# A change to a kernel

A Trainium2 kernel in raw Bass. Each change is traced through the code before it is run; then its result is given, and at the end why.

## The kernel

This version passes the check below. Parts that the changes do not touch are left out, as marked.

~~~python
import concourse.bass as bass
from concourse import mybir
from contextlib import ExitStack
def gps_layer(nc, x, src, dst, w_self0, w_neigh0, b0, w_self1, w_neigh1, b1,
              wq, wk, wv, wo, bo, router_w, w1, w2, gate_up, down, gate_w, out):
    f32, f32r, f16, b16 = mybir.dt.float32, mybir.dt.float32r, mybir.dt.float16, mybir.dt.bfloat16
    i32, u32 = mybir.dt.int32, mybir.dt.uint32
    ALU, ACT, AX = mybir.AluOpType, mybir.ActivationFunctionType, mybir.AxisListType
    N, D = x.shape
    E = src.shape[0]
    T = 128
    NT = -(-N // T)
    LAST = N - (NT - 1) * T
    EVEN = LAST // 16 * 16
    R = lambda i: T if i < NT - 1 else LAST
    KF = D // 128
    HW = D // 2
    HK = KF // 2
    TP, TQ = 628, 640
    TH = TP // 2
# ... lines 21 to 23 left out
    X = router_w.shape[1]
    XP = X + 2
    B, BS = 224, 256
# ... lines 27 to 31 left out
    assert SLOTC * 112 == SLOTS
    EVENC = E // 128
    NC = -(-E // 128)
    EDGES = E - EVENC * 128
    BINS = 2 * NT
    GE = 512
    GC = GE // 128
    NP = -(-NC // 16) * 16
    CU = (NP * 128 + BINS * (GE - 1)) // GE
    LC = CU * GC
    PU = KF
    PC = -(-NC // PU)
    GBUF, IL = 3, 2
# ... lines 45 to 50 stand in the diff
    V, K, Q, O = halves(wv), halves(wk), halves(wq), halves(wo)
    N0, S0, N1, S1 = halves(w_neigh0), halves(w_self0), halves(w_neigh1), halves(w_self1)
    G, U, Dn = halves(gate), halves(up), halves(down)
    STREAM = [V[0], V[1], K[0], K[1], Q[0], Q[1], O[0], O[1], N0[0], N0[1], S0[0], S0[1],
              N1[0], S1[0], N1[1], S1[1], G[0], U[0], G[1], U[1], Dn[0]]
    (J_V, J_K, J_Q, J_O, J_L0, J_L1, J_GU, J_D, J_X) = (0, 2, 4, 6, 8, 12, 16, 20, 21)
    w1v = w1.rearrange("e (k p) n -> p e k n", p=128)
    w2v = w2.rearrange("e (k p) n -> p e k n", p=128)
    RING = 4
    WARM = 13
    units = [("xt", 0)]
    for i in range(NT):
        units += [("v", 0, i)] + ([("xt", i + 1)] if i + 1 < NT else [])
# ... lines 64 to 76 left out
    units += [("at", n) for n in range(HK, KF)]
    mains = [(name, h, i) for name in ("o", "g0") for h in range(2) for i in range(NT)]
# ... lines 79 to 81 left out
    for m, key in enumerate(mains):
# ... lines 83 to 85 left out
            u += 1
    assert u == CU
    units += mixed
    counts_behind = {key: [k[1] for k in mixed[n + 1:mixed.index(mains[m + 1]) if m + 1 < len(mains) else None]]
# ... lines 90 to 100 stand in the diff
        units += [("gt", h * HK + n) for n in range(HK) if h or n >= GEARLY] + ([("pos",)] if h == 0 else [])
        units += [("up", h * HK + n) for n in range(HK)]
    units += [("sd", 0, 0)] + [("xe", s, f) for s in range(BC) for f in range(2)]
    units += [("sd", 0, i) for i in range(1, NT)]
    U0 = len(units)
    place = {key: n for n, key in enumerate(units)}
# ... lines 107 to 112 left out
    assert BU * RING == len(block_units)
    place.update({key: U0 + n for n, key in enumerate(block_units)})
    place.update({("sd", 1, i): U0 + i for i in range(NT)})
    slot = lambda key: place[key] % RING
    use = lambda key: place[key] // RING
    last_unit = {J_V: ("v", 0, NT - 1), J_V + 1: ("v", 1, NT - 1), J_GU: ("gt", HK - 1), J_GU + 1: ("up", HK - 1),
# ... lines 119 to 125 stand in the diff
    attn_d = nc.dram_tensor("attn_out", (N, D), f32, kind="Internal").ap()
    xn2_d = nc.dram_tensor("xn2_rows", (N, D), f32, kind="Internal").ap()
    slot_d = nc.dram_tensor("token_of_slot", (SLOTS, 1), u32, kind="Internal").ap()
    y_d = nc.dram_tensor("expert_rows", (SLOTS, D), f32, kind="Internal").ap()
    y_b = y_d.rearrange("(j r) f -> r j f", r=B)
    block_rows = lambda s: slice(s * 128, s * 128 + BROWS[s])
    y_block = lambda j, s, f0, f1: y_b[block_rows(s), bass.ds(j, 1), f0:f1].rearrange("p c f -> p (c f)")
    tile = lambda i: slice(i * T, i * T + R(i))
# ... lines 134 to 142 left out
    with ctx:
        sem = lambda name: ctx.enter_context(nc.semaphore(name))
        BASE = (nc.sbuf_base + 31) // 32 * 32
        def at(name, offset, shape, dt):
            return nc.alloc_sbuf_tensor_at(name, shape, dt, offset=BASE + offset)
# ... lines 148 to 152 left out
        R2 = R1 + R1S
        PAIR = 2 * KF * TQ * 4
        assert NT * 128 == TQ
        RC = R2 + PAIR
        CS = (NT * TP * 4 + 31) // 32 * 32
        RCS = 2 * CS
        RG = RC + RCS
        RGS = NT * D * 4
        o_misc = RG + RGS
# ... lines 162 to 166 left out
        x1 = at("x1", R1, [T, NT, D], f32)
        part = at("part", R1 + R1S // 2, [T, NT, D], f32)
# ... lines 169 to 171 left out
        TAIL = R2 + RGS
# ... lines 173 to 181 left out
        t2_hi = at("t2_hi", R2, [128, KF, TQ], f32r)
        t2_lo = at("t2_lo", R2 + PAIR // 2, [128, KF, TQ], f32r)
        n_hi = at("n_hi", R2 + HK * TQ * 4, [T, HK, NT, 128], f32r)
        n_lo = at("n_lo", R2 + PAIR // 2 + HK * TQ * 4, [T, HK, NT, 128], f32r)
# ... lines 186 to 193 left out
        c_f = at("c_f", RC, [T, NT, TP], f32)
        c_lo = at("c_lo", RC, [T, NT, TP], f32r)
        c_hi = at("c_hi", RC + CS, [T, NT, TP], f32r)
        v_tok = at("v_tok", RG, [T, NT, D], f32)
        at_hi = at("at_hi", RG, [128, KF, TQ], f32r)
        g_hi = at("g_hi", RG, [T, NT, HW], f32r)
        g_lo = at("g_lo", RG + RGS // 2, [T, NT, HW], f32r)
# ... lines 201 to 206 left out
        off = [R2]
        def following(name, shape, dt, size):
            t = at(name, off[0], shape, dt)
            off[0] += (shape[1] * (shape[2] if len(shape) > 2 else 1) * size + 31) // 32 * 32
            return t
# ... lines 212 to 241 left out
        off = [RC + RGS]
# ... lines 243 to 245 left out
        iota_n = following("iota_n", [128, TH, IL], f16, 2)
# ... lines 247 to 252 left out
        off = [RC + CS]
        dst_oh = [following(f"dst_oh{b}", [128, GC // IL * TH, IL], f16, 2) for b in range(GBUF)]
        bin_at = following("bin_at", [1, CU], i32, 4)
        assert off[0] <= RC + RGS
        off = [TAIL + 2 * HW * 4]
        src_oh = [following(f"src_oh{b}", [128, GC, 128], f16, 2) for b in range(GBUF)]
        assert off[0] <= TAIL + 2 * TP * 4 + KF * 512
        LIST = RC - (LC * 4 + 31) // 32 * 32
        list_f = at("list_f", LIST, [128, LC], f32)
        assert LIST >= TAIL + 2 * TP * 4 + KF * 512 + HK * TP * 4
        PA, PB_ = PC * 128 * 2, PC * LC * 2
        by_place = [at(f"by_place{b}", RC + b * (PA + PB_), [128, PC // IL * 128, IL], b16) for b in range(2)]
        by_column = [at("by_column0", RC + PA, [128, PC // IL * LC, IL], b16),
# ... lines 266 to 276 stand in the diff
        col = following("col", [T, 8], f32, 4)
        ve = col[:, 0:1]
        sq = col[:, 1:2]
# ... lines 280 to 291 stand in the diff
        tri = following("tri", [T, 128], f16, 2)
        ones16 = following("ones16", [T, T], f16, 2)
        tok_id = following("tok_id", [T, NT], u32, 4)
        slots = following("slots", [T, 2, NT], u32, 4)
# ... lines 296 to 299 left out
        assert BASE + off[0] <= nc.sbuf_usable_end, (BASE + off[0], nc.sbuf_usable_end)
        off = [o_route]
        lgT = following("lgT", [2 * XP, TP], f32, 4)
# ... lines 303 to 317 left out
        assert off[0] <= RG + RGS, (off[0], RG + RGS)
        ps = [ctx.enter_context(nc.psum_tensor(f"ps{n}", [128, 2, 512], f32)) for n in range(RING)]
        PS = lambda key: ps[slot(key)]
        PB = lambda key: ps[slot(key)][:, 0, :]
# ... lines 322 to 327 stand in the diff
        free = [sem(f"psum_free{n}") for n in range(RING)]
        w_loaded = [sem(f"w_loaded{n}") for n in range(2)]
        hi_done = sem("hi_done")
        lo_done = sem("lo_done")
        x_loaded = [sem(f"x_loaded{i}") for i in range(NT)]
        idx_loaded, b0_loaded = sem("idx_loaded"), sem("b0_loaded")
# ... lines 334 to 340 left out
        c_ready = sem("c_ready")
        ch_done = sem("ch_done")
        cl_done = sem("cl_done")
        hi_out = sem("hi_out")
        lo_out = sem("lo_out")
        pads_set = sem("pads_set")
        v_done = sem("v_done")
        k_max, k_expd, kt_done, ctx_done = sem("k_max"), sem("k_expd"), sem("kt_done"), sem("ctx_done")
        q_sub, q_expd, q_done, qt_done = sem("q_sub"), sem("q_expd"), sem("q_done"), sem("qt_done")
        bias_loaded = sem("bias_loaded")
# ... lines 351 to 356 stand in the diff
        t2_padded, route_set, slots_ready, table_ready = sem("t2_padded"), sem("route_set"), sem("slots_ready"), sem("table_ready")
        zero_stored, ids_stored, cols_loaded, xn2_stored = sem("zero_stored"), sem("ids_stored"), sem("cols_loaded"), sem("xn2_stored")
        idx_ready, xg_loaded = sem("idx_ready"), sem("xg_loaded")
        gate_done, prod_done = sem("gate_done"), sem("prod_done")
# ... lines 361 to 373 left out
        nth = {key: n + 1 for n, key in enumerate(results)}
# ... lines 375 to 380 left out
        def _(sp):
            def load_x(i):
                for p0, p1 in row_pieces(i):
                    sp.dma_start(x_s[p0:p1, i, :], x[i * T + p0:i * T + p1, :]).then_inc(x_loaded[i], 16)
            def load_first(s):
                sp.dma_start(w_raw[s][:, :, :], STREAM[0][:, s * HK:(s + 1) * HK, :]).then_inc(w_loaded[s], 16)
# ... lines 387 to 391 left out
            for to, of in ((src_i, src), (dst_i, dst)):
                sp.dma_start(to[:, 0:EVENC], of[0:EVENC * 128].rearrange("(p c) -> p c", c=EVENC)).then_inc(idx_loaded, 16)
# ... lines 394 to 397 left out
            sp.dma_start(b0_s[:, :], b0.rearrange("(k p) -> p k", p=128),
                         allow_slow_non_contiguous=True).then_inc(b0_loaded, 16)
            def load(job, view):
                for s in range(2):
                    sp.wait_ge(lo_done, 2 * (job - 1) + s + 1)
                    sp.dma_start(w_raw[s][:, :, :], view[:, s * HK:(s + 1) * HK, :]).then_inc(w_loaded[s], 16)
            for job in range(1, J_X):
                if job == J_O + 2:
                    sp.wait_ge(ready[slot(("at", KF - 1))], use(("at", KF - 1)) + 1)
# ... lines 407 to 413 stand in the diff
                        sp.dma_start(to, of).then_inc(x1_loaded, 16)
                    sp.dma_start(rw_raw[:, :, 0:X], router_w.rearrange("(k p) e -> p k e", p=128)).then_inc(rw_loaded, 16)
                    sp.dma_start(rw_raw[:, :, X:X + 1], gate_w.rearrange("(k p) e -> p k e", p=128),
                                 allow_slow_non_contiguous=True).then_inc(rw_loaded, 16)
                if job == J_GU + 1:
                    sp.wait_ge(ln_done, 2 * NT)
                    for of, to in in_pieces(part, xn2_d):
                        sp.dma_start(to, of).then_inc(xn2_stored, 16)
                load(job, STREAM[job])
            sp.wait_ge(table_ready, 1)
            blocks = sp.value_load(table[0:1, 1, 0:1], min_val=1, max_val=MAXB - 1)
            with sp.Fori(0, blocks) as j:
                expert = sp.value_load(table[0:1, 0, bass.ds(j, 1)], min_val=0, max_val=X - 1)
                for i in range(4):
                    for s in range(2):
                        sp.wait_ge(lo_done, j * 8 + (2 * (J_X + i - 1) + s + 1))
                        view = (w1v if i < 2 else w2v)[:, bass.ds(expert, 1), s * HK:(s + 1) * HK,
                                                       (i % 2) * HW:(i % 2 + 1) * HW]
                        sp.dma_start(w_raw[s][:, :, :], view.rearrange("p e k n -> p (e k) n")).then_inc(w_loaded[s], 16)
            for s in range(2):
                sp.wait_ge(lo_done, blocks * 8 + (2 * (J_X - 1) + s + 1))
                sp.dma_start(w_raw[s][:, :, :], Dn[1][:, s * HK:(s + 1) * HK, :]).then_inc(w_loaded[s], 16)
            for i in range(NT):
                for h in range(2):
                    sp.wait_ge(out_ready, 2 * i + h + 1)
                    cols_h = slice(h * HW, (h + 1) * HW)
                    for p0, p1 in row_pieces(i):
                        sp.dma_start(out[i * T + p0:i * T + p1, cols_h], x1[p0:p1, i, cols_h]).then_inc(out_stored, 16)
            sp.wait_ge(out_stored, 16 * 2 * (NT + 1))
# ... lines 443 to 532 left out
        def _(act):
            copy = nc.scalar.copy
            def wait_unit(key, base=None):
                act.wait_ge(ready[slot(key)], use(key) + 1 if base is None else base * BU + (use(key) + 1))
            def split_hi(job, base=None, quarters=(0, 1)):
                b = job % 2
                shift = (lambda v, per: v) if base is None else (lambda v, per: base * per + v)
                if job >= 2:
                    wait_unit(last_unit[job - 2], base)
                for s in quarters:
                    act.wait_ge(w_loaded[s], shift(16 * (job + 1), 64))
                    copy(w_hi[b][:, s * HK:(s + 1) * HK, :], w_raw[s][:, :, :]).then_inc(hi_done, 1)
            def hi_of(key, out_ap, in_ap, base=None):
                wait_unit(key, base)
                copy(out_ap, in_ap).then_inc(hi_out, 1)
# ... lines 548 to 594 left out
            for m in range(KF + KLAG - 1):
                if m < KF:
# ... lines 597 to 600 left out
                    nc.scalar.activation(k_exp[:, m % 2, 0:TH], PS(("k", m))[:, 0, 0:TH], ACT.Exp,
                                         bias=k_nm[:, m % 2:m % 2 + 1], accum_out=k_sum[:, m, 0:1])
                    nc.scalar.activation(k_exp[:, m % 2, TH:N], PS(("k", m))[:, 1, 0:LASTH], ACT.Exp,
                                         bias=k_nm[:, m % 2:m % 2 + 1], accum_out=k_sum[:, m, 1:2])
# ... lines 605 to 612 left out
            for m in range(2 * NT + QLAG):
# ... lines 614 to 619 left out
                if m >= QLAG:
# ... lines 621 to 627 left out
                    nc.scalar.drain().then_inc(free[slot(("qt", n))], 1)
# ... lines 629 to 635 left out
            def source_one_hots(g):
# ... lines 637 to 639 left out
                for c in range(GC):
                    nc.scalar.activation(src_oh[b][:, c, :], iota_c[:, 0:128, 0], ACT.Abs,
                                         bias=src_f[:, g * GC + c:g * GC + c + 1]).then_inc(src_abs, 1)
                act.wait_ge(src_abs, (g + 1) * GC)
                nc.scalar.activation(src_oh[b][:, :, :], src_oh[b][:, :, :], ACT.Relu, bias=1.0, scale=-1.0).then_inc(src_ready, 1)
            def attention_store(h, i):
                n = h * NT + i
                act.wait_ge(o_copied, n + 1)
                for p0, p1 in row_pieces(i):
                    act.dma_start(attn_d[i * T + p0:i * T + p1, h * HW:(h + 1) * HW],
                                  o_s[p0:p1, n % 2, :]).then_inc(o_stored[n % 2], 16)
            columns = lambda ap: ap.rearrange("p (n t) -> p n t", t=128)
            def neighbour_hi(h, i):
                key = ("g0", h, i)
                if h == 0:
                    hi_of(key, g_hi[0:R(i), i, :], PS(key)[0:R(i), 0, :])
                else:
                    hi_of(key, n_hi[0:R(i), :, i, :], columns(PS(key)[0:R(i), 0, :]))
            act.wait_ge(ready[slot(("at", KF - 1))], use(("at", KF - 1)) + 1)
            for g in range(GBUF):
                source_one_hots(g)
            for key in mains:
                (attention_store if key[0] == "o" else neighbour_hi)(*key[1:])
                if key[2] in SPLIT_AT:
                    split_hi(next_job(key), quarters=(SPLIT_AT[key[2]],))
                for u in counts_behind[key]:
# ... lines 666 to 683 stand in the diff
                    hi_of(("g1", h, i), g_hi[0:R(i), i, :], PS(("g1", h, i))[0:R(i), 0, :])
                split_hi(J_L1 + 2 * h + 2)
            act.wait_ge(rw_loaded, 32)
            copy(rw_hi[:, :, :], rw_raw[:, :, :]).then_inc(rwh_done, 1)
            def normal_hi_2(i):
                wait_unit(("x2t", i))
                for f in range(2):
                    copy(t2_hi[:, f * HK:(f + 1) * HK, tile(i)],
                         PS(("x2t", i))[:, f, 0:HK * R(i)].rearrange("p (k t) -> p k t", t=R(i))).then_inc(hi_out, 1)
# ... lines 693 to 702 left out
            copy(lgT[:, :].rearrange("p (c n) -> p c n", c=2), PS(("lg",))[0:2 * XP, :, 0:TH]).then_inc(lgT_done, 1)
            act.wait_ge(lgT_done, 1)
            nc.scalar.drain().then_inc(free[slot(("lg",))], 1)
            def gate(n):
# ... lines 707 to 715 left out
                nc.scalar.drain().then_inc(free[slot(key)], 1)
# ... lines 717 to 773 left out
        def _(dve):
            V_ = nc.vector
            def split_lo(job, base=None, quarters=(0, 1)):
                b = job % 2
                for s in quarters:
                    done = 2 * job + s + 1
                    dve.wait_ge(hi_done, done if base is None else base * 8 + done)
                    k = slice(s * HK, (s + 1) * HK)
                    V_.tensor_tensor(w_lo[b][:, k, :], w_raw[s][:, :, :], as32(w_hi[b][:, k, :]),
                                     ALU.subtract).then_inc(lo_done, 1)
            def lo_of(key, out_ap, in_ap, hi_ap, base=None):
                dve.wait_ge(hi_out, nth[key] if base is None else base * BR + nth[key])
                V_.tensor_tensor(out_ap, in_ap, as32(hi_ap), ALU.subtract).then_inc(lo_out, 1)
                dve.wait_ge(lo_out, nth[key] if base is None else base * BR + nth[key])
                dve.sem_inc(free[slot(key)], 1)
            def wait_unit(key, base=None):
                dve.wait_ge(ready[slot(key)], use(key) + 1 if base is None else base * BU + (use(key) + 1))
# ... lines 791 to 1017 left out
            for m in range(2 * NT + QLAG):
                if m < 2 * NT:
# ... lines 1020 to 1034 left out
                    V_.scalar_tensor_tensor(heads(q_b), heads(q_b), float(DH) ** -0.5,
                                            wide(q_sum[0:rows, :]), ALU.mult, ALU.mult).then_inc(q_done, 1)
# ... lines 1037 to 1045 left out
            dve.wait_ge(ready[slot(("at", KF - 1))], use(("at", KF - 1)) + 1)
# ... lines 1047 to 1051 left out
            def attention_out(h, i):
                key, n = ("o", h, i), h * NT + i
                wait_unit(key)
                if n >= 2:
                    dve.wait_ge(o_stored[n % 2], 16 * sum(len(row_pieces(b % NT)) for b in range(n % 2, n, 2)))
                V_.tensor_tensor(o_s[0:R(i), n % 2, :], PS(key)[0:R(i), 0, :], bias_o[0:R(i), 0, h * HW:(h + 1) * HW],
                                 ALU.add).then_inc(o_copied, 1)
                V_.drain().then_inc(free[slot(key)], 1)
            columns = lambda ap: ap.rearrange("p (n t) -> p n t", t=128)
# ... lines 1061 to 1067 left out
            def add_counts(u, at_bin):
# ... lines 1069 to 1071 left out
                V_.drain().then_inc(free[slot(key)], 1)
            def load_bins(us):
                if not us:
                    return ()
                return nc.values_load_multi_w_load_instructions(
                    bin_at[0:1, us[0]:us[-1] + 1], engines=(mybir.EngineType.DVE,), min_val=0, max_val=(BINS - 1) * TH)[1]
            dve.wait_ge(bin_at_ready, 1)
            dve.wait_ge(c_cleared, 1)
            for key in mains:
                bins_at = load_bins(counts_behind[key])
                (attention_out if key[0] == "o" else neighbour_lo)(*key[1:])
                for u, at_bin in zip(counts_behind[key], bins_at):
                    add_counts(u, at_bin)
                    if u + GBUF < CU:
# ... lines 1086 to 1117 stand in the diff
                    dve.wait_ge(hi_out, nth[("x2t", i, f)])
                    V_.tensor_tensor(t2_lo[at_], PS(("x2t", i))[:, f, 0:HK * R(i)].rearrange("p (k t) -> p k t", t=R(i)),
                                     as32(t2_hi[at_]), ALU.subtract).then_inc(lo_out, 1)
                V_.drain().then_inc(free[slot(("x2t", i))], 1)
            for h in range(2):
                split_lo(J_L1 + 2 * h + 1)
# ... lines 1124 to 1139 stand in the diff
                            V_.tensor_tensor(rw_lo[:, :, :], rw_raw[:, :, :], as32(rw_hi[:, :, :]),
                                             ALU.subtract).then_inc(rwl_done, 1)
                        V_.drain()
                        moments(x1[0:R(i), i, :], R(i))
# ... lines 1144 to 1147 left out
            ex = lambda ap: ap.unsqueeze(2).to_broadcast([T, NT, X])
            ti = lambda ap: ap.unsqueeze(1).to_broadcast([T, NT, X])
# ... lines 1150 to 1157 left out
            V_.drain().then_inc(free[slot(("lt",))], 1)
            V_.reduce_max(r1[:, :], lg[:, :, 0:X], axis=AX.X)
            V_.drain()
            V_.tensor_tensor(pr[:, :, :], lg[:, :, 0:X], ex(r1[:, :]), ALU.subtract).then_inc(lg_sub, 1)
# ... lines 1162 to 1184 left out
            V_.tensor_tensor(mm[:, :, :], m1[:, :, :], m2[:, :, :], ALU.add).then_inc(m_ready, 1)
            def shared_lo(h):
                for n in range(h * HK, (h + 1) * HK):
# ... lines 1188 to 1190 left out
                    V_.tensor_tensor(moving(key), moving(key), gate_s[:, n % HK, :].rearrange("p (c n) -> p c n", c=2),
                                     ALU.mult).then_inc(prod_done, 1)
# ... lines 1193 to 1277 left out
        def _(pe):
            mat = nc.tensor.matmul
            def claim(key, base=None):
                if base is not None:
                    pe.wait_ge(free[slot(key)], base * BU + use(key))
                elif use(key) > 0:
                    pe.wait_ge(free[slot(key)], use(key))
            def passes(out_ap, left, right, start, stop):
                (lh, ll), (rh, rl) = left, right
                mat(out_ap, lh, rh, start=start, stop=False)
                mat(out_ap, lh, rl, start=False, stop=False)
                return mat(out_ap, ll, rh, start=False, stop=stop)
# ... lines 1290 to 1292 left out
            def by_tokens(key, out_ap, operand, job, tokens, start=True, stop=True, arrives=None):
                wh, wl = w_hi[job % 2], w_lo[job % 2]
                for k in range(KF):
                    if arrives and arrives(k) is not None:
                        pe.wait_ge(lo_out, arrives(k))
                    last = passes(out_ap, [t[:, k, tokens] for t in operand], (wh[:, k, :], wl[:, k, :]),
                                  start and k == 0, stop and k == KF - 1)
                return last
            def by_features(key, n, operand, job, stop=True, banks=(0, 1)):
                wh, wl = w_hi[job % 2], w_lo[job % 2]
                for c in banks:
                    for k in range(KF):
                        w_cols = slice(n % HK * 128, (n % HK + 1) * 128)
                        last = passes(PS(key)[:, c, 0:TH], (wh[:, k, w_cols], wl[:, k, w_cols]),
                                      [t[:, k, c * TH:(c + 1) * TH] for t in operand], k == 0, stop and k == KF - 1)
                return last
            XT, T2, AT, SH, HE = (xt_hi, xt_lo), (t2_hi, t2_lo), (at_hi, at_lo), (s_hi, s_lo), (he_hi, he_lo)
            def transposes(key, source, count, width, ins, base=None):
                claim(key, base)
                for a in range(count):
                    last = nc.tensor.transpose(PB(key)[:, a * width:(a + 1) * width], source(a), ident[0:ins, 0:ins])
                last.then_inc(ready[slot(key)], 1)
            def values(h, i):
# ... lines 1316 to 1318 left out
                for k in range(KF):
# ... lines 1320 to 1322 left out
                    last = passes(PB(key)[0:R(i), :], [t[:, k, tile(i)] for t in XT],
# ... lines 1324 to 1327 left out
            def across(key, source, i):
                claim(key)
                for k in range(KF):
                    last = nc.tensor.transpose(PS(key)[:, k // HK, k % HK * R(i):(k % HK + 1) * R(i)],
# ... lines 1332 to 1342 left out
            def permute(u):
# ... lines 1344 to 1346 left out
                of = chunks_of(u)
                for n, c in enumerate(of):
                    rows = 128 if c < EVENC else EDGES
                    last = mat(PB(key)[:, 0:LC], by_place[u % 2][0:rows, n // IL * 128:(n // IL + 1) * 128, n % IL],
# ... lines 1351 to 1353 left out
            def count(u):
# ... lines 1355 to 1359 left out
                for c in range(GC):
                    q, in_q = c // IL, c % IL
                    last = mat(PB(key)[:, 0:TH], src_oh[b][:, c, :], dst_oh[b][:, q * TH:(q + 1) * TH, in_q],
# ... lines 1363 to 1374 left out
            def context(c):
# ... lines 1376 to 1380 left out
                for p in range(HK):
                    m = c * HK + p
                    for i in range(NT):
                        last = mat(PS(key)[:, 0, p * 128:(p + 1) * 128], k_tok[0:R(i), i, m * 128:(m + 1) * 128],
                                   v_tok[0:R(i), i, m * 128:(m + 1) * 128], start=i == 0, stop=i == NT - 1)
                last.then_inc(ready[slot(key)], 1)
            def keys_back(m):
# ... lines 1388 to 1390 left out
                for i in range(NT):
                    last = nc.tensor.transpose(PS(key)[0:R(i), i // 4, i % 4 * 128:(i % 4 + 1) * 128],
                                               k_exp[:, m % 2, tile(i)], ident[:, :])
                last.then_inc(ready[slot(key)], 1)
            for m in range(KF + KLAG - 1):
                if m < KF:
# ... lines 1397 to 1402 left out
                    by_features(key, m, XT, J_K + m // HK).then_inc(ready[slot(key)], 1)
# ... lines 1404 to 1406 left out
            def attend(n):
# ... lines 1408 to 1411 left out
                for c in range(2):
                    last = mat(PS(key)[:, c, 0:TH], ctx_s[:, n, :], q_t[n // HK][:, n % HK, c * TH:(c + 1) * TH], start=True, stop=True)
                last.then_inc(ready[slot(key)], 1)
            for m in range(2 * NT + QLAG):
                if m < 2 * NT:
# ... lines 1417 to 1420 left out
                    by_tokens(key, PS(key)[0:R(m % NT), 0, :], XT, J_Q + m // NT, tile(m % NT)).then_inc(ready[slot(key)], 1)
# ... lines 1422 to 1434 left out
            def attention_out(h, i):
# ... lines 1436 to 1439 left out
                by_tokens(key, PS(key)[0:R(i), 0, :], AT, J_O + h, tile(i),
                          arrives=(lambda k: nth[("at", k)]) if h == i == 0 else None).then_inc(ready[slot(key)], 1)
            def neighbours(h, i):
                key = ("g0", h, i)
                if i == 0:
                    weights(J_L0 + h)
                claim(key)
                by_tokens(key, PS(key)[0:R(i), 0, :], XT, J_L0 + h, tile(i)).then_inc(ready[slot(key)], 1)
            for key in mixed:
                if key[0] == "cnt":
                    count(key[1])
                elif key[0] == "o":
                    attention_out(*key[1:])
# ... lines 1453 to 1473 stand in the diff
            key = ("deg",)
# ... lines 1475 to 1485 stand in the diff
                itself(n)
                aggregate(n)
            def normal_across(i):
                key = ("x2t", i)
                pe.wait_ge(ln_done, NT + i + 1)
                claim(key)
                for k in range(KF):
                    last = nc.tensor.transpose(PS(key)[:, k // HK, k % HK * R(i):(k % HK + 1) * R(i)],
                                               part[0:R(i), i, k * 128:(k + 1) * 128], ident[0:R(i), 0:R(i)])
                last.then_inc(ready[slot(key)], 1)
            for h in range(2):
                job = J_L1 + 2 * h
                weights(job)
                for i in range(NT):
                    key = ("g1", h, i)
                    claim(key)
                    by_tokens(key, PS(key)[0:R(i), 0, :], T2, job, tile(i),
                              arrives=(lambda k: nth[("h", k)]) if h == i == 0 else None).then_inc(ready[slot(key)], 1)
                weights(job + 1)
# ... lines 1505 to 1515 stand in the diff
            assert TH <= (NT - 2) * T
            weights(J_GU)
            def gates(n, c):
                if c == 0:
                    claim(("gt", n))
                last = by_features(("gt", n), n, T2, J_GU, banks=(c,))
                if c == 1:
                    last.then_inc(ready[slot(("gt", n))], 1)
            def logits(c):
                for k in range(KF):
                    of_half = slice(c * TH, (c + 1) * TH)
                    mat(PS(("lg",))[0:2 * XP, c, 0:TH], rw[:, k, :], t2_hi[:, k, of_half], start=k == 0, stop=False)
                    last = mat(PS(("lg",))[0:XP, c, 0:TH], rw_hi[:, k, :], t2_lo[:, k, of_half], start=False, stop=k == KF - 1)
                return last
            pe.wait_ge(lo_out, nth[("x2t", NT - 3, 1)])
# ... lines 1531 to 1537 left out
            pe.wait_ge(lo_out, nth[("x2t", NT - 1, 1)])
            logits(1).then_inc(ready[slot(("lg",))], 1)
# ... lines 1540 to 1544 left out
            for i in range(NT):
                last = nc.tensor.transpose(PS(key)[0:R(i), 0, i * 2 * XP:(i + 1) * 2 * XP], lgT[:, tile(i)],
                                           ident[0:2 * XP, 0:2 * XP])
            last.then_inc(ready[slot(key)], 1)
            for h in range(2):
                for a, name in enumerate(("gt", "up")):
                    job = J_GU + 2 * h + a
                    weights(job)
                    for n in range(GEARLY if job == J_GU else h * HK, (h + 1) * HK):
                        key = (name, n)
                        claim(key)
                        by_features(key, n, T2, job).then_inc(ready[slot(key)], 1)
                    if h == 0 and a == 0:
# ... lines 1558 to 1560 left out
                        for i in range(NT):
                            out_ap = PS(key)[0:T, 0, i * X:(i + 1) * X]
# ... lines 1563 to 1565 left out
                        for i in range(NT):
                            last = mat(PS(key)[0:T, 1, 0:X], ones16[0:R(i), 0:T], mm[0:R(i), i, :], start=i == 0, stop=i == NT - 1)
# ... lines 1568 to 1583 left out
            with pe.Fori(0, blocks) as j:
                pe.wait_ge(lo_out, j * BR + R0)
                for h in range(2):
                    wh, wl = weights(J_X + h, j)
                    for n in range(h * HK // 2, (h + 1) * HK // 2):
                        key = ("he", n)
                        claim(key, j)
                        for a in range(2):
                            w_cols = slice((2 * n + a) % HK * 128, ((2 * n + a) % HK + 1) * 128)
                            for k in range(KF):
                                mat(PS(key)[:, a, 0:2 * B], wh[:, k, w_cols], xe[:, :, k, 0:B], start=k == 0, stop=False)
                                last = mat(PS(key)[:, a, 0:B], wl[:, k, w_cols], xe_hi[:, k, 0:B], start=False, stop=k == KF - 1)
# ... lines 1596 to 1635 left out
~~~

## The check

Each version is built for the chip and then run in the instruction-level simulator with its race detector on. The run must end, and the outputs must be finite and agree with the reference within bounds. A version can fail by a data race, a semaphore race, a deadlock, NaN or inf, wrong values, a read of memory that it has not written, or a refusal by the build. The simulator fills memory that was never written with NaN and refuses most reads of bytes that still belong to an earlier tile.

## Change 1, to the kernel above

~~~diff
--- before.py
+++ after.py
@@ -45,6 +45,11 @@
     GSH = 9
     CODE, SIGN = 64, 256
     EPS = 1e-5
+    EXACT = 4096
+    SPARE = E // (EXACT + 1)
+    SEL0 = T - 32
+    SELN = -(-(LAST + SPARE - SEL0) // 8) * 8
+    RX = lambda i: T if i < NT - 1 else LAST + SPARE
     assert (NT - 1) * T + LAST == N and EDGES == 32 and TH % 2 == 0 and CODE + TH // 2 < 255 and GE == 1 << GSH and LC <= 256
     halves = lambda m: [m[:, h * HW:(h + 1) * HW].rearrange("(k p) n -> p k n", p=128) for h in range(2)]
     gate, up = gate_up[:, 0:D], gate_up[:, D:2 * D]
@@ -90,11 +95,14 @@
                      for m, key in enumerate(mains) for n in [mixed.index(key)]}
     chunks_of = lambda u: range(u * PC, min((u + 1) * PC, NC))
     next_job = lambda key: (J_O if key[0] == "o" else J_L0) + key[1] + 1
-    units += [("deg",)] + [("h", n) for n in range(KF)]
+    units += [("hs", 0), ("hs", 1), ("deg",), ("hs", 2), ("over",), ("hs", 3), ("sel", 0), ("sel", 1), ("sel", 2)]
+    units += [("h", n) for n in range(HK)]
+    for n in range(HK, KF):
+        units += [("hs", n), ("h", n)]
     for h in range(2):
         units += [("g1", h, i) for i in range(NT)]
         for i in range(NT):
-            units += [("x1", h, i)] + ([("x2t", i - 1)] if h and i else [])
+            units += [("x1", h, i)] + ([("sel", 3 + h)] if i == 0 else []) + ([("x2t", i - 1)] if h and i else [])
     GEARLY = 2
     units += [("gt", 0), ("lg",), ("gt", 1), ("x2t", NT - 1), ("lt",)]
     for h in range(2):
@@ -119,7 +127,7 @@
                  J_GU + 2: ("gt", KF - 1), J_GU + 3: ("up", KF - 1), J_D: ("sd", 0, NT - 1)}
     for h in range(2):
         last_unit.update({J_K + h: ("k", (h + 1) * HK - 1), J_Q + h: ("q", (h + 1) * NT - 1), J_O + h: ("o", h, NT - 1),
-                          J_L0 + h: ("g0", h, NT - 1), J_L0 + 2 + h: ("h", (h + 1) * HK - 1),
+                          J_L0 + h: ("g0", h, NT - 1), J_L0 + 2 + h: ("hs", (h + 1) * HK - 1),
                           J_L1 + 2 * h: ("g1", h, NT - 1), J_L1 + 2 * h + 1: ("x1", h, NT - 1),
                           J_X + h: ("he", (h + 1) * HK // 2 - 1), J_X + 2 + h: ("y", h, BC - 1)})
     assert J_D == J_X - 1 and place[last_unit[J_D]] == U0 - 1
@@ -266,11 +274,23 @@
                      at("by_column1", TAIL + 2 * TP * 4 + KF * 512, [128, PC // IL * LC, IL], b16)]
         assert PC % IL == 0 and PU * PC == NP and PB_ % 32 == 0
         assert 2 * PA + PB_ <= RGS - 256 and PB_ <= HK * TP * 4
+        z_first = at("z_first", R2, [128, HK, TQ], f32)
+        z_s = at("z_s", RC, [128, 2, TP], f32)
+        z_own = at("z_own", RC + 2 * TP * 4, [128, 2, TP], f32)
+        deg_r = at("deg_r", RC + 4 * TP * 4, [T, TP], f32)
+        assert 5 * TP * 4 <= CS
         deg_s = at("deg_s", TAIL + 2 * HW * 4, [T, TP], f32)
+        off = [TAIL + 2 * HW * 4 + (TP * 4 + 31) // 32 * 32]
+        iota_s = following("iota_s", [T, SELN], f32, 4)
+        c_max = following("c_max", [T, NT], f32, 4)
+        over = following("over", [T, NT], f16, 2)
+        over_sum = following("over_sum", [T, NT], f32, 4)
+        over_row = following("over_row", [T, 1], f32, 4)
+        spare = following("spare", [T, NT], f32, 4)
+        assert off[0] <= TAIL + 2 * TP * 4 + KF * 512
         col_sum = at("col_sum", TAIL + 2 * HW * 4, [T, TP], f32)
         off = [o_misc]
         ident = following("ident", [128, 128], f32, 4)
-        ones = following("ones", [128, 128], f32, 4)
         b0_s = following("b0_s", [128, KF], f32, 4)
         st = following("st", [T, 2, 6], f32, 4)
         mv = following("mv", [T, 2], f32, 4)
@@ -280,12 +300,18 @@
         rs = col[:, 2:3]
         rt = col[:, 3:4]
         nm = col[:, 4:5]
+        o_sel = off[0]
         k_m2 = following("k_m2", [128, 2, 2], f32, 4)
         k_nm = following("k_nm", [128, 2], f32, 4)
         k_sum = following("k_sum", [128, KF, 2], f32, 4)
         k_rs = following("k_rs", [128, KF], f32, 4)
         q_m = following("q_m", [T, HH], f32, 4)
         q_sum = following("q_sum", [T, HH], f32, 4)
+        ones = following("ones", [128, 128], f32, 4)
+        sel_oh = at("sel_oh", o_sel, [T, NT, SELN], f32r)
+        deg_p = at("deg_p", o_sel + (NT + 1) * SELN * 4, [T, NT], f32)
+        ident_r = at("ident_r", o_sel + NT * SELN * 4, [T, SELN], f32r)
+        assert o_sel + (NT + 1) * SELN * 4 + 32 <= off[0] and SELN % 8 == 0
         rw_raw = following("rw_raw", [128, KF, XP], f32, 4)
         rw = following("rw", [128, KF, 2 * XP], f32r, 4)
         rw_hi, rw_lo = rw[:, :, 0:XP], rw[:, :, XP:2 * XP]
@@ -322,6 +348,8 @@
         as32 = lambda ap: ap.bitcast(f32)
         as_i = lambda t: t[:, :].bitcast(i32)
         moving = lambda key: PS(key)[:, :, 0:TH]
+        own = lambda n: z_first[:, n, 0:TP] if n < HK else z_own[:, n % 2, :]
+        by_half = lambda ap: ap.rearrange("p (c n) -> p c n", c=2)
         def halved(t, k, p=128):
             return t[0:p, k, 0:TP].rearrange("p (c n) -> p c n", c=2)
         ready = [sem(f"psum_ready{n}") for n in range(RING)]
@@ -351,6 +379,8 @@
         o_copied = sem("o_copied")
         o_stored = [sem(f"o_stored{n}") for n in range(2)]
         h_relu = sem("h_relu")
+        own_out = sem("own_out")
+        over_ready, sel_ready, rows_moved = sem("over_ready"), sem("sel_ready"), sem("rows_moved")
         x1_loaded = sem("x1_loaded")
         rw_loaded, rwh_done, rwl_done = sem("rw_loaded"), sem("rwh_done"), sem("rwl_done")
         lgT_done, lg_sub, lg_expd, m_ready = sem("lgT_done"), sem("lg_sub"), sem("lg_expd"), sem("m_ready")
@@ -407,7 +437,7 @@
                     sp.dma_start(bias_o[:, 0, :], bo.partition_broadcast(T)).then_inc(bias_loaded, 16)
                     sp.dma_start(bias_o[:, 1, :], b1.partition_broadcast(T)).then_inc(bias_loaded, 16)
                 if job == J_L1 + 2:
-                    sp.wait_ge(ready[slot(("h", KF - 1))], use(("h", KF - 1)) + 1)
+                    sp.wait_ge(ready[slot(("hs", KF - 1))], use(("hs", KF - 1)) + 1)
                     sp.wait_ge(o_stored[0], 16 * (NT + 1))
                     sp.wait_ge(o_stored[1], 16 * (NT + 1))
                     for to, of in in_pieces(x1, x) + in_pieces(part, attn_d):
@@ -666,18 +696,34 @@
                     if u + GBUF < CU:
                         wait_unit(("cnt", u))
                         source_one_hots(u + GBUF)
-            for h in range(2):
-                split_hi(J_L0 + 2 + h + 1)
-                if h == 0:
-                    for n in range(NT):
-                        act.wait_ge(c_ready, n + 1)
-                        copy(c_hi[:, n, :], c_f[:, n, :]).then_inc(ch_done, 1)
-                for n in range(HK):
-                    if h == 0 and n == 0:
-                        act.wait_ge(o_stored[0], 16 * (NT + 1))
-                        act.wait_ge(o_stored[1], 16 * (NT + 1))
-                    act.wait_ge(h_relu, h * HK + n + 1)
-                    hi_of(("h", h * HK + n), halved(t2_hi, h * HK + n), moving(("h", h * HK + n)))
+            act.wait_ge(c_ready, 1)
+            for n in range(NT):
+                copy(c_hi[:, n, :], c_f[:, n, :]).then_inc(ch_done, 1)
+            act.wait_ge(b0_loaded, 16)
+            def own_rows(n):
+                wait_unit(("hs", n))
+                if n >= HK + 2:
+                    act.wait_ge(h_relu, n - 1)
+                nc.scalar.activation(by_half(own(n)), moving(("hs", n)), ACT.Identity, bias=b0_s[:, n:n + 1]).then_inc(own_out, 1)
+                act.wait_ge(own_out, n + 1)
+                nc.scalar.drain().then_inc(free[slot(("hs", n))], 1)
+            def hidden_hi(n):
+                act.wait_ge(h_relu, n + 1)
+                nc.scalar.activation(t2_hi[:, n, 0:TP], z_s[:, n % 2, :], ACT.Relu).then_inc(hi_out, 1)
+            own_rows(0)
+            own_rows(1)
+            split_hi(J_L0 + 3)
+            own_rows(2)
+            own_rows(3)
+            act.wait_ge(o_stored[0], 16 * (NT + 1))
+            act.wait_ge(o_stored[1], 16 * (NT + 1))
+            for n in range(HK):
+                hidden_hi(n)
+            for n in range(HK, KF):
+                own_rows(n)
+                if n == HK:
+                    split_hi(J_L1)
+                hidden_hi(n)
             for h in range(2):
                 split_hi(J_L1 + 2 * h + 1)
                 for i in range(NT):
@@ -1086,32 +1132,65 @@
                         one_hots(u + GBUF)
                 if key[2] in SPLIT_AT:
                     split_lo(next_job(key), quarters=(SPLIT_AT[key[2]],))
+            V_.tensor_scalar(iota_s[:, :], iota_n[:, 0:2 * SELN:2, 0], float(CODE + LAST - SEL0 - 1 + EXACT), None, ALU.subtract)
+            V_.drain().then_inc(c_ready, 1)
             V_.tensor_tensor(col_sum[:, :], c_f[:, 0, :], c_f[:, 1, :], ALU.add)
             for n in range(2, NT):
                 V_.drain()
                 V_.tensor_tensor(col_sum[:, :], col_sum[:, :], c_f[:, n, :], ALU.add)
             V_.drain().then_inc(col_summed, 1)
-            wait_unit(("deg",))
-            V_.tensor_scalar(deg_s[:, :].rearrange("p (c n) -> p c n", c=2), moving(("deg",)), 1.0, None, ALU.max)
-            V_.drain().then_inc(free[slot(("deg",))], 1)
-            V_.reciprocal(deg_s[:, :], deg_s[:, :])
+            V_.reduce_max(c_max[:, :], c_f[:, :, :], axis=AX.X)
             V_.drain()
-            for n in range(NT):
-                V_.tensor_tensor(c_f[:, n, :], c_f[:, n, :], deg_s[:, :], ALU.mult).then_inc(c_ready, 1)
+            V_.tensor_scalar(over[:, :], c_max[:, :], float(EXACT), None, ALU.is_gt)
+            V_.drain().then_inc(over_ready, 1)
+            V_.tensor_tensor_scan(over_sum[:, :], ones[:, 0:NT], over[:, :], 0.0, ALU.mult, ALU.add)
             for n in range(NT):
                 dve.wait_ge(ch_done, n + 1)
                 V_.tensor_tensor(c_lo[:, n, :], c_f[:, n, :], as32(c_hi[:, n, :]), ALU.subtract).then_inc(cl_done, 1)
+            wait_unit(("deg",))
+            V_.tensor_scalar(by_half(deg_s[:, :]), moving(("deg",)), 1.0, None, ALU.max)
+            V_.tensor_scalar(deg_p[:, 0:NT - 1], PS(("deg",))[:, 0, TH:TH + NT - 1], 1.0, None, ALU.max)
+            V_.tensor_scalar(deg_p[0:LAST, NT - 1:NT], PS(("deg",))[0:LAST, 0, TH + NT - 1:TH + NT], 1.0, None, ALU.max)
+            V_.drain().then_inc(free[slot(("deg",))], 1)
+            V_.reciprocal(deg_p[:, 0:NT - 1], deg_p[:, 0:NT - 1])
+            V_.reciprocal(deg_p[0:LAST, NT - 1:NT], deg_p[0:LAST, NT - 1:NT])
+            V_.scalar_tensor_tensor(spare[:, :], over[:, :], float(-EXACT), over_sum[:, :], ALU.mult, ALU.add)
+            wait_unit(("over",))
+            V_.reduce_sum(over_row[:, :], PS(("over",))[:, 0, 0:NT], axis=AX.X)
+            V_.drain().then_inc(free[slot(("over",))], 1)
+            V_.tensor_scalar(spare[:, :], spare[:, :], over_row[:, 0:1], None, ALU.add)
+            V_.drain()
+            V_.tensor_copy(ident_r[:, :], ident[:, SEL0:SEL0 + SELN])
+            V_.tensor_tensor(sel_oh[:, :, :], iota_s[:, :].unsqueeze(1).to_broadcast([T, NT, SELN]),
+                             spare[:, :].unsqueeze(2).to_broadcast([T, NT, SELN]), ALU.is_equal)
+            V_.drain().then_inc(sel_ready, 1)
             split_lo(J_L0 + 3)
-            dve.wait_ge(b0_loaded, 16)
-            for h in range(2):
-                if h:
-                    split_lo(J_L0 + 2 + h + 1)
-                for n in range(h * HK, (h + 1) * HK):
-                    key = ("h", n)
-                    wait_unit(key)
-                    V_.tensor_scalar(moving(key), moving(key), b0_s[:, n:n + 1], 0.0, ALU.add,
-                                     ALU.max).then_inc(h_relu, 1)
-                    lo_of(key, halved(t2_lo, n), moving(key), halved(t2_hi, n))
+            def move_rows(n, to):
+                key = ("sel", n)
+                wait_unit(key)
+                left = PS(key)[0:LAST + SPARE - SEL0, :, 0:TH] if n == 0 else PS(key)[0:LAST + SPARE - SEL0, 0, :]
+                if n == 2:
+                    left = columns(left)
+                V_.tensor_copy(to, left).then_inc(rows_moved, 1)
+                dve.wait_ge(rows_moved, n + 1)
+                dve.sem_inc(free[slot(key)], 1)
+            spare_rows = slice(SEL0, LAST + SPARE)
+            move_rows(0, by_half(c_hi[spare_rows, NT - 1, :]))
+            V_.reciprocal(deg_r[:, :], deg_s[:, :])
+            move_rows(1, g_hi[spare_rows, NT - 1, :])
+            move_rows(2, n_hi[spare_rows, :, NT - 1, :])
+            for n in range(KF):
+                if n == HK:
+                    split_lo(J_L1)
+                key = ("h", n)
+                wait_unit(key)
+                V_.tensor_tensor(by_half(z_s[:, n % 2, :]), moving(key), by_half(deg_r[:, :]), ALU.mult)
+                V_.drain().then_inc(free[slot(key)], 1)
+                dve.wait_ge(own_out, n + 1)
+                V_.tensor_tensor(z_s[:, n % 2, :], z_s[:, n % 2, :], own(n), ALU.add).then_inc(h_relu, 1)
+                dve.wait_ge(hi_out, nth[key])
+                V_.scalar_tensor_tensor(t2_lo[:, n, 0:TP], z_s[:, n % 2, :], 0.0, as32(t2_hi[:, n, 0:TP]), ALU.max,
+                                        ALU.subtract).then_inc(lo_out, 1)
             def normal_lo_2(i):
                 for f in range(2):
                     at_ = (slice(None), slice(f * HK, (f + 1) * HK), tile(i))
@@ -1124,16 +1203,21 @@
                 for i in range(NT):
                     key = ("g1", h, i)
                     lo_of(key, g_lo[0:R(i), i, :], PS(key)[0:R(i), 0, :], g_hi[0:R(i), i, :])
-                split_lo(J_L1 + 2 * h + 2)
+                split_lo(J_L1 + 2 * h + 2, quarters=(0,))
+                move_rows(3 + h, g_hi[spare_rows, NT - 1, :])
+                split_lo(J_L1 + 2 * h + 2, quarters=(1,))
                 dve.wait_ge(x1_loaded, 16 * 2 * PIECES)
                 cols_h = slice(h * HW, (h + 1) * HW)
                 for i in range(NT):
                     key = ("x1", h, i)
+                    x1_h = x1[0:R(i), i, cols_h]
+                    V_.tensor_tensor(x1_h, x1_h, part[0:R(i), i, cols_h], ALU.add)
                     wait_unit(key)
-                    x1_h = x1[0:R(i), i, cols_h]
+                    V_.drain()
+                    V_.scalar_tensor_tensor(x1_h, PS(key)[0:R(i), 1, :], deg_p[0:R(i), i:i + 1], x1_h, ALU.mult, ALU.add)
+                    V_.drain()
                     V_.tensor_tensor(x1_h, x1_h, PS(key)[0:R(i), 0, :], ALU.add)
                     V_.drain().then_inc(free[slot(key)], 1)
-                    V_.tensor_tensor(x1_h, x1_h, part[0:R(i), i, cols_h], ALU.add)
                     if h == 1:
                         if i == 0:
                             dve.wait_ge(rwh_done, 1)
@@ -1453,21 +1537,33 @@
                 else:
                     neighbours(*key[1:])
             def itself(n):
-                key = ("h", n)
+                key = ("hs", n)
                 if n % HK == 0:
                     weights(J_L0 + 2 + n // HK)
                 claim(key)
-                by_features(key, n, XT, J_L0 + 2 + n // HK, stop=False)
+                by_features(key, n, XT, J_L0 + 2 + n // HK).then_inc(ready[slot(key)], 1)
+            def rows_selected(n, out_ap, source, identity):
+                key = ("sel", n)
+                for i in range(NT):
+                    mat(out_ap, sel_oh[0:R(i), i, :], source[i], start=i == 0, stop=False)
+                return mat(out_ap, ident_r[0:LAST, :], identity, start=False, stop=True)
+            def select(n, of):
+                key = ("sel", n)
+                claim(key)
+                rows_selected(n, PS(key)[0:SELN, 0, :], of, of[NT - 1]).then_inc(ready[slot(key)], 1)
             def aggregate(n):
                 key = ("h", n)
+                claim(key)
                 h, a = n // HK, n % HK
                 for c in range(2):
                     for i in range(NT):
-                        pe.wait_ge(cl_done, i + 1)
-                        left = ((g_hi[0:R(i), i, a * 128:(a + 1) * 128], g_lo[0:R(i), i, a * 128:(a + 1) * 128]) if h == 0 else
-                                (n_hi[0:R(i), a, i, :], n_lo[0:R(i), a, i, :]))
-                        last = passes(PS(key)[:, c, 0:TH], left, [t[0:R(i), i, c * TH:(c + 1) * TH] for t in (c_hi, c_lo)],
-                                      False, i == NT - 1)
+                        if i == NT - 1 and c == 0 and n % HK == 0:
+                            pe.wait_ge(rows_moved, 2 + h)
+                        hi, lo = (g_hi[0:RX(i), i, a * 128:(a + 1) * 128], g_lo[0:R(i), i, a * 128:(a + 1) * 128]) if h == 0 else (
+                            n_hi[0:RX(i), a, i, :], n_lo[0:R(i), a, i, :])
+                        of_half = slice(c * TH, (c + 1) * TH)
+                        mat(PS(key)[:, c, 0:TH], lo, c_hi[0:R(i), i, of_half], start=i == 0, stop=False)
+                        last = mat(PS(key)[:, c, 0:TH], hi, c_hi[0:RX(i), i, of_half], start=False, stop=i == NT - 1)
                 last.then_inc(ready[slot(key)], 1)
             itself(0)
             itself(1)
@@ -1475,11 +1571,29 @@
             pe.wait_ge(col_summed, 1)
             claim(key)
             for c in range(2):
-                last = mat(PS(key)[0:T, c, 0:TH], ones[0:T, 0:T], col_sum[:, c * TH:(c + 1) * TH], start=True, stop=True)
+                mat(PS(key)[0:T, c, 0:TH], ones[0:T, 0:T], col_sum[:, c * TH:(c + 1) * TH], start=True, stop=True)
+            for i in range(NT):
+                last = mat(PS(key)[0:R(i), 0, TH + i:TH + i + 1], col_sum[:, tile(i)], ones[0:T, 0:1], start=True, stop=True)
             last.then_inc(ready[slot(key)], 1)
-            for n in range(2, HK):
-                itself(n)
+            itself(2)
+            key = ("over",)
+            pe.wait_ge(over_ready, 1)
+            claim(key)
+            mat(PS(key)[:, 0, 0:NT], tri[:, :], over[:, :], start=True, stop=True).then_inc(ready[slot(key)], 1)
+            itself(3)
+            key = ("sel", 0)
+            pe.wait_ge(sel_ready, 1)
+            pe.wait_ge(cl_done, NT)
+            claim(key)
+            for c in range(2):
+                of_half = slice(c * TH, (c + 1) * TH)
+                last = rows_selected(0, PS(key)[0:SELN, c, 0:TH], [c_lo[0:R(i), i, of_half] for i in range(NT)],
+                                     c_hi[0:LAST, NT - 1, of_half])
+            last.then_inc(ready[slot(key)], 1)
             pe.wait_ge(lo_out, nth[("g0", 1, NT - 1)])
+            select(1, [g_hi[0:R(i), i, :] for i in range(NT)])
+            select(2, [n_hi[0:R(i), :, i, :] for i in range(NT)])
+            pe.wait_ge(rows_moved, 1)
             for n in range(HK):
                 aggregate(n)
             for n in range(HK, KF):
@@ -1505,11 +1619,16 @@
                 for i in range(NT):
                     key = ("x1", h, i)
                     claim(key)
-                    by_tokens(key, PS(key)[0:R(i), 0, :], T2, job + 1, tile(i), stop=False)
-                    pe.wait_ge(lo_out, nth[("g1", h, NT - 1)])
+                    by_tokens(key, PS(key)[0:R(i), 0, :], T2, job + 1, tile(i))
+                    if i == 0:
+                        pe.wait_ge(lo_out, nth[("g1", h, NT - 1)])
+                        select(3 + h, [g_hi[0:R(s), s, :] for s in range(NT)])
                     for s in range(NT):
-                        last = passes(PS(key)[0:R(i), 0, :], [t[0:R(s), s, tile(i)] for t in (c_hi, c_lo)],
-                                      (g_hi[0:R(s), s, :], g_lo[0:R(s), s, :]), False, s == NT - 1)
+                        if i == 0 and s == NT - 1:
+                            pe.wait_ge(rows_moved, 4 + h)
+                        mat(PS(key)[0:R(i), 1, :], c_hi[0:R(s), s, tile(i)], g_lo[0:R(s), s, :], start=s == 0, stop=False)
+                        last = mat(PS(key)[0:R(i), 1, :], c_hi[0:RX(s), s, tile(i)], g_hi[0:RX(s), s, :], start=False,
+                                   stop=s == NT - 1)
                     last.then_inc(ready[slot(key)], 1)
                     if h and i:
                         normal_across(i - 1)
~~~

### Trace

1. The hunks in order.
- Constants: `EXACT = 4096`, `SPARE`, `SEL0 = 96`, `SELN`, `RX`.
- `units`: new keys `hs`, `over`, `sel`; the PSUM ring order changes. `last_unit` and the SP wait move from `("h", …)` to `("hs", …)`.
- New SBUF names: `z_first` at R2; `z_s`, `z_own`, `deg_r` at RC; `iota_s` to `spare` behind `deg_s`; `sel_oh`, `ident_r`, `deg_p` over `k_m2` onward; `ones` moved behind `q_sum`.
- New semaphores `own_out`, `over_ready`, `sel_ready`, `rows_moved`.
- ACT: `c_hi` copies, `own_rows`, `hidden_hi`.
- DVE: unnormalised counts, selection one-hots, `move_rows`, `z_s` scaling, new `x1` sum.
- PE: `itself` closes its own group; `select`; a two-pass `aggregate`; extra `deg` columns; `x1` uses bank 1.

2. Numbers. `NT * 128 == TQ` gives NT = 5. `own_rows(0..3)` and `itself(3)` fit HK = 4, so KF = 8, D = 1024, HW = 512, TH = 314. CS = 5·628·4 = 12560, rounded to 12576. `deg_r` ends at 5·2512 = 12560 ≤ CS. N, LAST and E are not printed, so SELN cannot be formed.

3. Does `sel_oh` overwrite `ones` while it is still read? `ones` now follows `q_sum`, and the assert lets `sel_oh`/`ident_r` reach into it. Its readers:
- The `deg` matmuls. DVE passes `wait_unit(("deg",))` before writing `sel_oh`.
- The scan, earlier on DVE, with `V_.drain().then_inc(free[slot(("deg",))], 1)` between.
Those two waits close it for the printed readers.

4. `z_s`, `z_own`, `deg_r` overlay `c_lo` at RC. The last reader of `c_lo` is the `("sel", 0)` matmul. DVE writes `deg_r` after `move_rows(0, …)`, which holds `wait_unit(("sel",0))`. ACT first writes `z_own` in `own_rows(4)`, after `hidden_hi(3)` waited `h_relu >= 4`, which DVE raises after that same wait. The overlay is ordered.

5. Ring positions, with p = place of `("hs",0)`: hs0 p, hs1 p+1, deg p+2, hs2 p+3, over p+4, hs3 p+5, sel0–2 p+6..8, h0–3 p+9..12, hs4 p+13, h4 p+14. Each claim needs the unit four back freed:
- over needs hs0, hs3 needs hs1: ACT `own_rows` frees them.
- sel0 needs deg: DVE frees it.
- sel1 needs hs2: ACT passes `split_hi(J_L0 + 3)` first, which waits on `("g0",1,4)` and the load, both earlier.
- h1 needs sel0, hs4 needs h0.
`split_hi(J_L1)` waits `last_unit[J_L0+2] = ("hs",3)`, and `split_lo(J_L1)` at n = 4 on DVE waits for it after `own_rows(4)`. PE's hs4 needs only job 11, split earlier. No cycle forms here.

6. The `x1` units: order `x1(h,0)`, `sel(3+h)`, `x1(h,1)`. PE holds x1(h,0) while claiming sel(3+h), whose slot belongs to g1(h,2), freed by `lo_of`. DVE runs `move_rows(3 + h, …)` before the `x1` loop, so `pe.wait_ge(rows_moved, 4 + h)` is met. Do the moved rows of `g_hi` collide with PE reads? Rows 96.. of tile 4 are read at s = 4 only after that wait; the `select` read ends before `ready`. For h = 1, ACT's `hi_of` rewrite of `g_hi` follows g1(1,i), which PE issues after all x1(0,·) matmuls; the Trainium skill, "TensorE: Matmul & The Clock Gate", states that matmuls complete in program order.

7. `deg` bank 0: five more `start=True` matmuls write columns 314..318. They clear bits, not data, and nothing accumulates there afterwards, so columns 0..313 survive.

8. `z_s` reuse on DVE, by trip:
- n = 0: mult writes `z_s[:,0]`, drain, add (`h_relu` = 1), wait `hi_out`, the stt reads `z_s[:,0]`.
- n = 2: mult rewrites `z_s[:,0]`. ACT's read was covered by the n = 0 `hi_out` wait; DVE's own stt of n = 0 precedes the drain of n = 1.
- The add → stt read-after-write is carried through ACT: `h_relu`, then `hi_out`.
- `deg_r`: the reciprocal is followed by `move_rows(1)` with `dve.wait_ge(rows_moved, 2)` on a later DVE instruction before the first mult.
- `z_own`: `own_rows(6)` waits `h_relu >= 5`, the add of n = 4 that read `z_own[:,0]`; n = 7 waits 6, the add of n = 5.

9. `t2_hi` against `z_first` and `n_hi`. `t2_hi[:, n]` for n < 4 lies at R2 + n·2560, the same bytes as `z_first[:, n]`. ACT writes it after `h_relu >= n+1`, the add that read `own(n)`. Ordered. For n ≥ 4, `t2_hi[:, n]` lies at R2 + 10240 + (n−4)·2560, which is `n_hi[:, n−4]`; `aggregate(n)` reads only a = n−4, finished before `ready` of `("h", n)`. `t2_lo`/`n_lo` follow the same pattern.

10. Who owned R2's first 10240 bytes before `z_first`? The passing code writes there in `hi_of(("h",0), halved(t2_hi,0), …)`, and before that write it has
`act.wait_ge(o_stored[0], 16 * (NT + 1))` and the same for `o_stored[1]`, under `if h == 0 and n == 0`.
These waits guard against the `attention_store` DMAs that read `o_s`. The allocator line `off = [R2]` starts a run of `following` buffers at R2. The declaration of `o_s` is left out; the position of the waits is the printed evidence that it lies under `t2_hi[:, 0:4]`. Its size, 2·512·4 = 4096 bytes, fits within `z_first[:, 0:2]`.

11. In the new ACT order, `own_rows(0)` to `own_rows(3)` write `z_first[:, n, 0:TP]` (R2 + 0, 2560, 5120, 7680), and the two `o_stored` waits stand after them, before `hidden_hi`. Is there an indirect order from the last stores? DVE's `attention_out` waits `o_stored` only for `range(n % 2, n, 2)`, so at n = 8 it covers stores up to 6 and at n = 9 up to 7. Stores 8 and 9 are waited on by SP at `J_L1 + 2` and by these moved ACT waits only. ACT issued those DMAs itself, but the Trainium skill, "DMA: Bandwidth & Descriptors", states that only the completion semaphore orders a DMA. `own_rows(0)` waits only `b0_loaded`, `c_ready` and `("hs",0)`, none downstream of stores 8 and 9. The activation write and the DMA read of `o_s` are therefore unordered.

12. Remaining places, briefly.
- `c_ready` is one increment on a drain after the last `add_counts`; ACT waits for 1.
- `over_sum` → `spare`: the deg drain lies between. `spare` stt → add: the over drain lies between.
- `x1` loop at h = 0: drains separate each read-after-write on `x1_h`.
- Build legality: `sel_oh`, `ident_r` and the moved rows are written as f32r by DVE, as `c_lo` already is; `move_rows` copies PSUM partitions from 0 to SBUF partitions from 96 with one input. The one-column fp32 `deg` matmuls write a PSUM column each. No printed line makes these illegal.

13. Weighing. The ring, the `c_lo` overlay and the `z_s` loop close on quoted waits. The open fault is step 11: a write into R2 moved ahead of the `o_stored` waits that guarded it, leaving a missing order on every schedule. It depends on `o_s` lying under `z_first`. A build refusal would come earlier but has no printed cause. The forecast is a data race between `own_rows` and the last attention stores.

Verdict before the run: it fails with a data race (chance of passing: 36 in 100).

### Result

The version passed the check.

## Why change 1 passed

A near version read memory that it had not written, or went out of bounds:

~~~text
RuntimeError: Attempt to read data for sbuf tensor ident_r_154 (id: 111) accessed memory that's potentially conflicting with
  - ident_153 (line 154, 
~~~

From that version to this one (the hunks that bear on the fault; 4 others are left out):

~~~diff
--- before.py
+++ after.py
@@ -291,5 +292,4 @@
         off = [o_misc]
         ident = following("ident", [128, 128], f32, 4)
-        ident_r = at("ident_r", o_misc, [128, 128], f32r)
         b0_s = following("b0_s", [128, KF], f32, 4)
         st = following("st", [T, 2, 6], f32, 4)
@@ -309,7 +309,8 @@
         q_sum = following("q_sum", [T, HH], f32, 4)
         ones = following("ones", [128, 128], f32, 4)
-        sel_oh = at("sel_oh", o_sel, [T, NT, 32], f32r)
-        deg_p = at("deg_p", o_sel + NT * 32 * 4, [T, NT], f32)
-        assert o_sel + NT * 32 * 4 + 32 <= off[0]
+        sel_oh = at("sel_oh", o_sel, [T, NT, SELN], f32r)
+        deg_p = at("deg_p", o_sel + (NT + 1) * SELN * 4, [T, NT], f32)
+        ident_r = at("ident_r", o_sel + NT * SELN * 4, [T, SELN], f32r)
+        assert o_sel + (NT + 1) * SELN * 4 + 32 <= off[0] and SELN % 8 == 0
         rw_raw = following("rw_raw", [128, KF, XP], f32, 4)
         rw = following("rw", [128, KF, 2 * XP], f32r, 4)
@@ -1160,6 +1161,8 @@
             V_.tensor_scalar(spare[:, :], spare[:, :], over_row[:, 0:1], None, ALU.add)
             V_.drain()
-            V_.tensor_tensor(sel_oh[:, :, :], iota_s[:, :].unsqueeze(1).to_broadcast([T, NT, 32]),
-                             spare[:, :].unsqueeze(2).to_broadcast([T, NT, 32]), ALU.is_equal).then_inc(sel_ready, 1)
+            V_.tensor_copy(ident_r[:, :], ident[:, SEL0:SEL0 + SELN])
+            V_.tensor_tensor(sel_oh[:, :, :], iota_s[:, :].unsqueeze(1).to_broadcast([T, NT, SELN]),
+                             spare[:, :].unsqueeze(2).to_broadcast([T, NT, SELN]), ALU.is_equal)
+            V_.drain().then_inc(sel_ready, 1)
             split_lo(J_L0 + 3)
             def move_rows(n, to):
@@ -1544,9 +1547,9 @@
                 for i in range(NT):
                     mat(out_ap, sel_oh[0:R(i), i, :], source[i], start=i == 0, stop=False)
-                return mat(out_ap, ident_r[0:LAST, SEL0:T], identity, start=False, stop=True)
+                return mat(out_ap, ident_r[0:LAST, :], identity, start=False, stop=True)
             def select(n, of):
                 key = ("sel", n)
                 claim(key)
-                rows_selected(n, PS(key)[0:32, 0, :], of, of[NT - 1]).then_inc(ready[slot(key)], 1)
+                rows_selected(n, PS(key)[0:SELN, 0, :], of, of[NT - 1]).then_inc(ready[slot(key)], 1)
             def aggregate(n):
                 key = ("h", n)
~~~

The new PE operand `ident_r` is where the near version broke. It is read by `mat(out_ap, ident_r[0:LAST, :], identity, start=False, stop=True)`.

The near version declared `ident_r = at("ident_r", o_misc, [128, 128], f32r)` over the bytes of `ident`, and no printed line wrote it under that name. The message names that pair, `ident_r_154` against `ident_153`. It does not name the reader, which is likely the closing matmul of `rows_selected`. The deciding rule is the simulator's, shown in the message: it refuses most reads of bytes that still belong to another tensor. What the alias would do on a chip is not run.

This version places `ident_r` at `o_sel + NT * SELN * 4`, between `sel_oh` and `deg_p`. `V_.tensor_copy(ident_r[:, :], ident[:, SEL0:SEL0 + SELN])` fills it, and `V_.drain().then_inc(sel_ready, 1)` follows. PE passes `pe.wait_ge(sel_ready, 1)` before its first selection. The Trainium skill, "PSUM — Partial Sum Buffer", states that a drain waits until the engine is idle, so that increment covers both the copy and `sel_oh`.

The moved `o_stored` waits still precede `hidden_hi(0)`. Its `hi_out` increment gates DVE's first write of `t2_lo` through `dve.wait_ge(hi_out, nth[key])`. `o_s` likely lies under `t2_lo`, not under `z_first`; its declaration is not printed.

The trace in hindsight. Step 10 went wrong: "the position of the waits is the printed evidence that it lies under `t2_hi[:, 0:4]`". It assumed the waits guard the ACT write that follows them. They equally guard DVE's `t2_lo` write, through `hi_out` in `lo_of`.

The printed offsets point there. `RGS` = 5·1024·4 = 20480 and `PAIR // 2` = 8·640·4 = 20480, so `TAIL` is the start of `t2_lo`. `src_oh`, `deg_s` and `col_sum` begin at `TAIL + 2 * HW * 4`, leaving 4096 bytes, the size step 10 itself computed for `o_s`. That gap begins 10240 bytes past the end of `z_first`.

Steps 11 and 13 built on the unchecked placement. The run reported no such race, so "unordered" writes onto `o_s` are unsupported. Step 12 checked only the dtype of `ident_r`, not that `sel_ready` orders its write before PE's read. Step 9's closing "follow the same pattern" holds only for n ≥ 4: `t2_lo[:, 0:4]` starts at `TAIL`, over `deg_s` and likely `o_s`, not over `z_first`. The ring and semaphore counts of steps 5 to 9 recount correctly.

To carry over. When a change moves a DMA-completion wait behind new writes, place the DMA's source buffer from the printed offsets, and follow the wait through later semaphores to other engines' writes, before calling a race. For a tensor declared over another's bytes, find the write under the new name and the wait that puts it before the first read.
